# A change to a kernel

A Trainium2 kernel in raw Bass. Each change is traced through the code before it is run; then its result is given, and at the end why.

## The inputs

From the reference program:

~~~python
kernel_name = 'mk_seq_postln_d2_jaxref_r8_320b33'
~~~

The reference program's inputs, by name, type and shape:

~~~text
L0_attn_x: float32 [1, 2048, 128]
L0_attn_wq: float32 [128, 1024]
L0_attn_wk_down: float32 [128, 64]
L0_attn_wv_down: float32 [128, 64]
L0_attn_wk_up: float32 [32, 128]
L0_attn_wv_up: float32 [32, 128]
L0_attn_wo: float32 [1024, 128]
L0_ffn_w_gate: float32 [352, 128]
L0_ffn_w_up: float32 [352, 128]
L0_ffn_w_down: float32 [128, 352]
L1_attn_Wq: float32 [128, 128]
L1_attn_bq: float32 [128]
L1_attn_Wk: float32 [32, 128]
L1_attn_bk: float32 [32]
L1_attn_Wv: float32 [32, 128]
L1_attn_bv: float32 [32]
L1_attn_Wo: float32 [128, 128]
L1_attn_bo: float32 [128]
L1_ffn_gate_w: float32 [128, 8]
L1_ffn_gate_b: float32 [8]
L1_ffn_expert_w: float32 [8, 128, 128]
L1_ffn_expert_b: float32 [8, 128]
~~~

## The kernel

This version passes the check below. Parts that the changes do not touch are left out, as marked.

~~~python
import numpy as np
import concourse.bass as bass
from concourse import mybir
from contextlib import ExitStack
P = 128
T = 2048
D = 128
NT = T // P
QC = 512
NC = T // QC
QT = QC // P
HG = 4
LAT = 32
SHIFT = 3 * LAT
KR = SHIFT + 1
G0, G1 = 2, 4
HD0, HD1 = 128, 8
FF = 352
FB = 16
NE = 8
EPS = 1e-5
NEG = -1e30
VW0, VW1 = 32, 32
EXPONENT = 0x7f800000
NS = 4
NP_RING = 8
QUANT_STAGES = 11
LEAD, LEAD1 = 5 / 16, 1 / 4
QUERY_LEAD = 2 / 3
BEGUN = 4
APART = 4
EXPERTS_AT, EXPERTS_LAST = 11, 3
PARTS1 = 3 * HD1
BAND = 64
PAIRS = HG // 2
CONST_W = 3 * P + 10
def constants():
    c = np.zeros((P, CONST_W), np.float32)
    i = np.arange(P)
    c[:, 0:P] = np.eye(P)
    c[:, P:2 * P] = np.where(i[:, None] > i[None, :], NEG, 0.0)
    c[:, 2 * P:3 * P] = np.where(i[None, :] > i[:, None], NEG, 0.0)
    c[:, 3 * P:3 * P + 4] = -0.5
    c[:, 3 * P + 4] = (i % BAND) // HD1 == 1
    c[:, 3 * P + 5] = (i % BAND) // HD1 == 2
    c[:, 3 * P + 6:3 * P + 10] = (i % BAND == PARTS1)[:, None]
    return c
def build(nc, A):
    f32, f32r, bf16, u32 = mybir.dt.float32, mybir.dt.float32r, mybir.dt.bfloat16, mybir.dt.uint32
    ACT, ALU, AX = mybir.ActivationFunctionType, mybir.AluOpType, mybir.AxisListType.X
    ctx = ExitStack()
    with ctx:
        def sb(name, shape, dt=f32):
            return ctx.enter_context(nc.sbuf_tensor(name, shape, dt))
        def flat(x):
            return x.rearrange("p q d -> p (q d)")
        def sem(name):
            return ctx.enter_context(nc.semaphore(name))
        const = sb("const", [P, CONST_W])
        ident, minus_half = const[:, 0:P], const[:, 3 * P:3 * P + 4]
        low_k, low_q, ones_row = const[:, 3 * P + 4:3 * P + 5], const[:, 3 * P + 5:3 * P + 6], const[:, 3 * P + 6:3 * P + 10]
        ident_b = sb("ident_b", [P, P], bf16)
        mask_kq = sb("mask_kq", [P, P], bf16)
        mask_qk = sb("mask_qk", [P, P], bf16)
        X = sb("X", [P, NT, D])
        XT = sb("XT", [P, T])
        KO0 = sb("KO0", [KR, G0, T], f32r)
        QO = sb("QO", [KR, 3, HG, QC], f32r)
        KO1 = sb("KO1", [P, G1, T], f32r)
        Q1 = sb("Q1", [P, G1, PAIRS, QC], f32r)
        V0 = sb("V0", [P, NT, G0, VW0])
        V1 = sb("V1", [P, NT, G1, VW1])
        MP = sb("MP", [P, 4, HG, QT, NC])
        MS = sb("MS", [P, HG * QT])
        MR = sb("MR", [HG * QT, P], f32r)
        PR = sb("PR", [P, NP_RING, QC])
        OS = sb("OS", [P, 2, QC])
        OR = sb("OR", [P, QT, HG])
        ON = sb("ON", [P, QT, D])
        ONT = sb("ONT", [P, G0, QC])
        R = sb("R", [P, QT, D])
        ST = sb("ST", [P, QT, 6])
        MV = sb("MV", [P, QT, 2])
        VE = sb("VE", [P, QT])
        RS = sb("RS", [P, QT])
        wkd = sb("wkd", [P, G0 * LAT])
        wvd = sb("wvd", [P, G0 * LAT])
        wup = sb("wup", [LAT, 2, HD0])
        wupT = sb("wupT", [P, 2, LAT])
        WQF = sb("WQF", [P, G0, P])
        WK3 = sb("WK3", [P, G0, SHIFT])
        WVO = sb("WVO", [P, G0, D])
        wg = sb("wg", [P, 3, D])
        wu = sb("wu", [P, 3, D])
        wd = sb("wd", [P, FF])
        WGT = sb("WGT", [P, FF])
        WUT = sb("WUT", [P, FF])
        WDT = sb("WDT", [P, 3, D])
        NQ = QT * FF
        qa = sb("qa", [P, NQ])
        qc = sb("qc", [P, NQ])
        qs = sb("qs", [P, NQ // FB])
        qr = sb("qr", [P, NQ // FB])
        H = sb("H", [P, QT, FF])
        wq = flat(H[:, :, :])[:, 0:1024]
        wqT = qc[:, 0:1024].rearrange("p (h d) -> p h d", d=D)
        XQ = sb("XQ", [P, QT, D])
        XQT = sb("XQT", [P, QC])
        HQT = sb("HQT", [P, QT, 3, P])
        wo = HQT[:, :, :, :].rearrange("p q j d -> p (q j) d")[:, 0:8, :]
        Wq1, Wo1 = sb("Wq1", [P, D]), sb("Wo1", [P, D])
        Wkv1 = sb("Wkv1", [2 * LAT, D])
        WO1T = sb("WO1T", [P, D])
# ... lines 114 to 116 left out
        bq13, bk13 = sb("bq13", [P, PAIRS, G1]), sb("bk13", [P, G1])
        bq_low, bk_low = sb("bq_low", [P, PAIRS, G1]), sb("bk_low", [P, G1])
# ... lines 119 to 125 left out
        ACC, GWT = XQ, HQT[0:NE, :, 0, :]
        TMP = [x[:, 0:NE * D].rearrange("p (e d) -> p e d", e=NE) for x in (qa, qc)]
        OUT = V0[:, 0:2 * QT, :, :].rearrange("p (t a) g w -> p t (a g w)", a=2)
        ones = sb("ones", [P, VW0])
        more = sb("more", [P, NE, D])
        ADDED = [x[:, j * QT:(j + 1) * QT, :].rearrange("p e d -> p (e d)") for x in (ew, more) for j in range(2)]
        UNUSED = sb("UNUSED", [P, 1])
        GL = sb("GL", [P, QT, NE])
        GP = sb("GP", [P, QT, NE])
        G2 = sb("G2", [P, QT, NE])
        GM = sb("GM", [P, QT, 1])
        GS = sb("GS", [P, QT, 1])
        GW = sb("GW", [P, QT, NE])
        ps = ctx.enter_context(nc.psum_tensor("ps", [P, 8, QC], f32))
        OUT_BANKS = (4, 5)
        SCORE_BANKS = (2, 3)
        ld = {n: sem("loaded_" + n) for n in ("x", "attn0", "ffn0", "attn1", "moe", "const", "experts")}
        side_full = sem("side_full")
        side_free = [sem(f"side_free{b}") for b in range(NS)]
        shifted = sem("shifted")
        ones_set = sem("ones_set")
        heads_copied = sem("heads_copied")
        made = sem("made")
        chain = sem("chain")
        score_full = sem("score_full")
        exp_done = sem("exp_done")
        pv_done = sem("pv_done")
        added = sem("added")
        out_free = sem("out_free")
        weights_ready = sem("weights_ready")
        q_ready = sem("q_ready")
# ... lines 157 to 165 left out
        block = ctx.enter_context(nc.Block())
        def buffer_of(layer, it):
            return it % 3 if layer == 0 else it
# ... lines 169 to 172 left out
        def band_of(h):
            return slice(h % 2 * BAND, (h % 2 + 1) * BAND)
        def maxima(layer, c, g, it, chunks=None):
# ... lines 176 to 179 left out
        def keys0(c):
            return [("xT", c)] + [("k0", g, c) for g in range(G0)] + [("v0", c)]
        def outs0(c, g):
            return [("out0", b, c, g) for b in range(2)]
# ... lines 184 to 199 left out
            return out + gaps("6 6 7 6 6 1 1 1 1", [("hqT", QT - 1), ("down", c), ("norm1", c), ("x2T", c)]
                              + [("k1", g, c) for g in range(G1)] + [("v1", c)])
# ... lines 202 to 210 left out
        SIDE_BY_SIDE = (P // VW0, P // VW1)
        iters0 = [(c, g) for c in range(NC) for g in range(G0)]
        SCALE = (HD0 ** -0.5, HD1 ** -0.5)
        VO = (V0, V1)
        def by_pool(layer, c, kt):
            return layer == 0 and kt < c * QT and (kt == 0 or kt % 2 == 1)
        def added_in(c):
            return max(0, sum(by_pool(0, c, kt) for kt in range(NT)) - 1) * HG
        MADE = ("row_max", "quant_x", "quant_h", "norm1", "norm2", "gate_w")
        IN_PARTS = ("q0", "k0", "k1", "q1")
        QUANTS = ("quant_x", "quant_h", "quant_w")
        BY_VECTOR = ("norm0", "quant_w", "stats", "final") + MADE
        BY_SCALAR = ("silu", "gate_exp")
        BANKLESS = BY_VECTOR + BY_SCALAR + ("out_copy", "sum")
        ON_ACT = ("xT", "wqT", "wupT", "fold_q", "fold_o", "v0", "wgT", "wuT", "wdT", "w1T", "on0", "on1", "xq",
                  "gate", "hqT", "x2T", "x3T", "gwT", "shift")
        def key_tiles(layer, c):
            return (c + 1) * QT if layer == 0 else NT
        def first_query(layer, c, kt):
            return max(0, kt - c * QT) * P if layer == 0 else 0
        def interleave(behind, many):
# ... lines 232 to 239 left out
        def iteration(layer, c, g, beside, behind, urgent, carry, it, begun=[]):
# ... lines 241 to 337 left out
        def name_of(item):
            kind = item[0]
            if kind in ("k0", "k1", "on0", "out0", "hqT", "wqT"):
                return item[:2]
            return (kind, *item[3:]) if kind in ("q0", "q1") else (kind,)
        def needs(step):
            kind = step[0]
            if kind == "max":
                _, layer, h, q, kc, c, g, b = step
                return [("q0", b), ("k0", g)] if layer == 0 else [("q1", b, h // 2), ("k1", g)]
            return {"fold_q": [("wqT", 0), ("wqT", 1), ("wupT",)], "fold_o": [("wupT",)],
                    "k0": [("xT",)], "v0": [("xT",)], "q0": [("xT",), ("fold_q",)],
                    "on0": [("out0", 0), ("out0", 1)], "on1": [("out1",)],
                    "y0": [("on0", 0), ("on0", 1), ("fold_o",)], "y1": [("on1",), ("w1T",)],
                    "gate": [("xq",), ("wgT",)], "up": [("wuT",)], "down": [("hqT", q) for q in range(QT)] + [("wdT",)],
                    "k1": [("x2T",), ("w1T",)], "v1": [("x2T",)], "q1": [("x2T",), ("w1T",)],
                    "logits": [("x3T",)], "ebias": [("gwT",)]}.get(kind, [])
        def is_made(step):
            return step[0] in MADE and not (step[0] in QUANTS and step[-1] < QUANT_STAGES - 1)
# ... lines 357 to 362 left out
        def is_zero(value):
            return isinstance(value, int) and value == 0
        class Count:
            def __init__(self, steps):
                kinds = [s[0] for s in steps]
                self.side = sum(is_side(s) for s in steps)
                self.made = sum(is_made(s) for s in steps)
                self.units = kinds.count("scores")
                self.heads = sum(k in IN_PARTS for k in kinds)
                self.rstd = sum(k in ("y0", "down", "y1", "stats") for k in kinds)
                self.acts = sum(k in BY_SCALAR for k in kinds)
                self.logits = kinds.count("logits")
                self.added = sum(s[0] == "scores" and s[5] > 0 and by_pool(s[1], s[2], s[5]) for s in steps)
                self.outs = kinds.count("out_copy")
                self.groups = kinds.count("q0")
                self.shifts = kinds.count("shift")
                self.iterations = sum(s[0] == "scores" and s[5:] == (0, 0) for s in steps)
                self.tiles = kinds.count("sum")
# ... lines 381 to 402 left out
        def parts(engine, walk):
            walk(program, Count([]), 0)
        @block.sync
        def _(sp):
            sp.dma_start(const[:, :], A["consts"]).then_inc(ld["const"], 16)
            sp.dma_start(X[:, :, :], A["L0_attn_x"].rearrange("b (t p) d -> p (b t) d", p=P)).then_inc(ld["x"], 16)
            for dst, src in ((wq, A["L0_attn_wq"]), (wkd[:, :], A["L0_attn_wk_down"]),
                             (wvd[:, :], A["L0_attn_wv_down"]), (wup[:, 0, :], A["L0_attn_wk_up"]),
# ... lines 411 to 437 left out
            def walk(steps, n, lag):
                k, chunks, units, experts = 0, 0, 0, False
                for step in steps:
                    units += step[0] == "scores"
                    if step[0] == "products" and step[1] == 1 and not experts:
                        experts = True
                        sp.wait_ge(pv_done, NP_RING + UNITS0)
                        sp.dma_start(ew[:, :, :], A["L1_ffn_expert_w"].rearrange("e k n -> k e n")).then_inc(ld["experts"], 16)
                    if step[0] == "shift":
                        sp.wait_ge(side_free[k % NS], n.side // NS + k // NS + 2)
                        if step[1] == 0:
                            dst = QO[SHIFT:KR, step[3], :, :].rearrange("o h (q p) -> o (h q) p", p=P)
                            sp.dma_start(dst.bitcast(f32), MR[:, :].bitcast(f32)).then_inc(shifted, 64)
                        else:
                            for h in range(HG):
                                row = band_of(h).start + PARTS1
                                dst = Q1[row:row + 1, step[3], h // 2, :].rearrange("o (q p) -> o q p", p=P)
                                sp.dma_start(dst.bitcast(f32), MR[h * QT:(h + 1) * QT, :].bitcast(f32)).then_inc(shifted, 16)
                    elif step[0] == "final":
                        chunks += 1
                        sp.wait_ge(tile_out, n.chunks + chunks)
                        c = step[1]
                        to = out_v[:, c * QT:(c + 1) * QT, :] if isinstance(c, int) else out_v[:, bass.ds(c * QT, QT), :]
                        sp.dma_start(to, OUT[:, :, :]).then_inc(stored, 16)
                    k += is_side(step)
# ... lines 463 to 466 left out
        def _(pe):
            def side_item(item, n, k):
# ... lines 469 to 535 left out
                elif kind == "max":
                    layer, h, q, kc, c, g, buf = item[1:]
                    n = (q + 1) * P if kc == c else QC
                    causal = kc == c
                    last = nc.tensor.matmul(bank[:, 0:n], QO[0:SHIFT, buf, h, q * P:(q + 1) * P],
                                            KO0[0:SHIFT, g, kc * QC:kc * QC + n], start=True, stop=not causal)
                    if causal:
                        last = nc.tensor.matmul(bank[:, n - P:n], ident_b[:, :], mask_qk[:, :], start=False, stop=True)
                elif kind == "shift":
                    last = nc.tensor.transpose(bank[0:HG * QT, 0:P], MS[:, :], ident)
                elif kind in ("out0", "out1"):
# ... lines 547 to 603 left out
            def scores(step, n, u):
                _, layer, c, g, it, kt, h = step
                nb = SCORE_BANKS[layer]
                q0 = first_query(layer, c, kt)
                causal = layer == 0 and kt >= c * QT
                pe.wait_ge(exp_done, n.units + 4 + max(0, u + 1 - nb))
                dst = ps[:, 8 - nb + u % nb, :]
                if layer == 0:
                    m = nc.tensor.matmul(dst[:, q0:QC], KO0[:, g, kt * P:(kt + 1) * P], QO[:, buffer_of(0, it), h, q0:QC],
                                         start=True, stop=not causal)
                else:
                    rows = band_of(h)
                    m = nc.tensor.matmul(dst[:, :], KO1[rows, g, kt * P:(kt + 1) * P], Q1[rows, it, h // 2, :], start=True, stop=True)
                if causal:
                    m = nc.tensor.matmul(dst[:, q0:q0 + P], ident_b[:, :], mask_kq[:, :], start=False, stop=True)
                m.then_inc(score_full, 1)
            def denominators(c, kt, n, u, q0):
                last = kt == key_tiles(0, c) - 1
                if not by_pool(0, c, kt):
                    pe.wait_ge(exp_done, n.units + u + 4 + HG)
                    for h in range(HG):
                        nc.tensor.matmul(ps[h * VW0:(h + 1) * VW0, OUT_BANKS[0], q0:QC], ones[:, :], PR[:, (u + h) % NP_RING, q0:QC],
                                         start=kt == (2 if c else 0), stop=last and c == 0)
                if last and c > 0:
                    added_at[0] += added_in(c)
                    pe.wait_ge(added, n.added + added_at[0])
                    for h in range(HG):
                        nc.tensor.matmul(ps[h * VW0:(h + 1) * VW0, OUT_BANKS[0], :], ones[:, :], ADDED[h],
                                         start=False, stop=True)
            def products(step, n, u, outs):
                _, layer, c, g, it, kt, h = step
                q0 = first_query(layer, c, kt)
                if kt == 0 and h == 0 and not (layer == 0 and it == 0):
                    pe.wait_ge(out_free, n.outs + outs)
                pe.wait_ge(exp_done, n.units + u + 5)
                if layer == 0 and h == 0:
                    denominators(c, kt, n, u, q0)
                dst = ps[h * VW1:(h + 1) * VW1, OUT_BANKS[1 - layer], q0:QC]
                nc.tensor.matmul(dst, VO[layer][:, kt, g, :], PR[:, u % NP_RING, q0:QC],
                                 start=kt == 0, stop=kt == key_tiles(layer, c) - 1).then_inc(pv_done, 1)
            q_at, added_at = {}, [0]
            def walk(steps, n, lag):
                k, u, p, made_here, outs, groups, its = 0, 0, -lag, 0, 0, 0, 0
                at, made_at = {}, {}
                if not is_zero(n.side):
                    for j in range(NS):
                        pe.wait_ge(side_free[j], n.side // NS + 1)
                for step in steps:
                    kind = step[0]
                    if is_made(step):
                        made_here += 1
                        made_at[name_of_made(step)] = made_here
                    outs += kind == "out_copy"
                    if kind == "q0":
                        groups += 1
                        q_at[step[3]] = n.groups + groups
                    if kind in BANKLESS:
                        continue
                    if kind == "products":
                        products(step, n, p, outs)
                        p += 1
                        continue
                    for name in needs(step):
                        if name in at:
                            j = at[name]
                            pe.wait_ge(side_free[j % NS], n.side // NS + j // NS + 2)
                            if kind == "max":
                                del at[name]
                    if kind == "scores":
                        if step[5:] == (0, 0):
                            if is_zero(n.units) and its == 0:
                                pe.wait_ge(ones_set, 1)
                            its += 1
                            pe.wait_ge(shifted, 64 * (n.iterations + its + 1))
                        scores(step, n, u)
                        u += 1
                        continue
                    if made_for(step) is not None:
                        pe.wait_ge(made, n.made + made_at[made_for(step)])
                    if kind in ("out0", "out1"):
                        pe.wait_ge(out_free, n.outs + outs)
                    if kind == "max" and step[1] == 0 and step[7] in q_at:
                        pe.wait_ge(q_ready, q_at.pop(step[7]))
                    if step == ("wqT", 0):
                        pe.wait_ge(ld["attn0"], 16 * 6)
                        pe.wait_ge(consts_set, 1)
                        pe.wait_ge(weights_ready, 1)
                    if kind == "w1T":
                        pe.wait_ge(ld["attn1"], N_ATTN1)
                        pe.wait_ge(ld["moe"], 48)
                    if step == ("expert", 0, 0):
                        pe.wait_ge(ld["experts"], 16)
                    if kind == "wgT":
                        pe.wait_ge(weights_ready, 2)
                    side_item(step, n, k)
                    at[name_of(step)] = k
                    k += 1
            pe.wait_ge(ld["const"], 16)
            pe.wait_ge(ld["x"], 16)
            parts(pe, walk)
        @block.scalar
        def _(act):
            def copy(out, in_):
                return nc.scalar.activation(out, in_, ACT.Copy)
            def side_item(item, n, k, lag):
# ... lines 709 to 712 left out
                def full():
                    act.wait_ge(side_full, n.side + k + 1)
                if kind in IN_PARTS:
                    full()
                    if kind == "q1":
                        g, _, it, pair = item[1:]
                        i = nc.scalar.activation(Q1[:, it, pair, :], bank, ACT.Identity, bias=bq_low[:, pair, g:g + 1],
                                                 scale=low_q)
                    elif kind == "q0":
                        for h in range(HG):
                            i = copy(QO[0:LAT, item[3], h, :], bank[h * LAT:(h + 1) * LAT, :])
                    elif kind == "k0":
                        i = copy(KO0[0:SHIFT, item[1], item[2] * QC:(item[2] + 1) * QC], bank[0:SHIFT, :])
                    else:
                        i = nc.scalar.activation(KO1[:, item[1], item[2] * QC:(item[2] + 1) * QC], bank, ACT.Identity,
                                                 bias=bk_low[:, item[1]:item[1] + 1], scale=low_k)
                    i.then_inc(heads_copied, 1)
                    heads_at[0] += 1
                    if kind == "q0":
                        act.wait_ge(heads_copied, n.heads + heads_at[0])
                        copy(QO[LAT:2 * LAT, item[3], :, :], QO[0:LAT, item[3], :, :]).then_inc(q_ready, 1)
                if kind not in ON_ACT:
                    return
                full()
                if kind == "xT" or kind == "x2T":
                    i = copy(XT[:, item[1] * QC:(item[1] + 1) * QC], bank)
                elif kind == "wqT":
                    i = copy(wqT[:, 4 * item[1]:4 * item[1] + 4, :], tiles)
# ... lines 741 to 783 left out
                elif kind == "gwT":
                    i = copy(GWT, bank[0:NE, :].rearrange("e (q p) -> e q p", p=P))
                i.then_inc(free, 1)
            pv_at, gate_at, shifts_at, heads_at = [0], [0], [0], [0]
            def walk(steps, n, lag):
                k, u, logits, sums, add_of = 0, 0, 0, 0, []
                pv_at[0] = shifts_at[0] = heads_at[0] = 0
                for step in steps:
                    kind = step[0]
                    if kind == "scores":
                        _, layer, c, g, it, kt, h = step
                        q0 = first_query(layer, c, kt)
                        nb = SCORE_BANKS[layer]
                        act.wait_ge(score_full, n.units + u + 1)
                        act.wait_ge(pv_done, n.units + u + 1)
                        if u >= NP_RING and add_of[u - NP_RING]:
                            act.wait_ge(added, add_of[u - NP_RING])
                        if by_pool(layer, c, kt):
                            add_of.append(sums + (h if kt == 0 else 0) + 1)
                            sums += kt > 0
                        else:
                            add_of.append(0)
                        nc.scalar.activation(PR[:, u % NP_RING, q0:QC], ps[:, 8 - nb + u % nb, q0:QC], ACT.Exp,
                                             scale=SCALE[layer]).then_inc(exp_done, 1)
                        u += 1
                    elif kind == "products":
                        if step[5] == key_tiles(step[1], step[2]) - 1:
                            pv_at[0] = pv_seen(steps, step)
                    elif kind == "out_copy":
                        act.wait_ge(pv_done, n.units + NP_RING - lag + pv_at[0])
                        bank = OUT_BANKS[step[1] if len(step) > 2 else 0]
                        copy(OS[:, step[1] % 2, :], ps[:, bank, :]).then_inc(out_free, 1)
                    elif kind == "silu":
                        j = gate_at[0]
                        act.wait_ge(side_free[j % NS], n.side // NS + j // NS + 2)
                        nc.scalar.activation(H[:, :, :], H[:, :, :], ACT.Silu).then_inc(act_out, 1)
                    elif kind == "gate_exp":
                        act.wait_ge(logits_ready, n.logits + logits)
                        nc.scalar.activation(GP[:, :, :], GL[:, :, :], ACT.Exp).then_inc(act_out, 1)
                    elif is_side(step):
                        logits += kind == "logits"
                        if kind == "gate":
                            gate_at[0] = k
                        side_item(step, n, k, lag)
                        k += 1
# ... lines 829 to 833 left out
        def _(pool):
# ... lines 835 to 853 left out
            def rstd(n):
                pool.wait_ge(var_ready, n)
                nc.gpsimd.tensor_tensor(RS[:, :], VE[:, :], minus_half, ALU.pow).then_inc(rstd_ready, 1)
            def add_up(h, unit, sums, first):
                p = PR[:, unit % NP_RING, :]
                pool.wait_ge(exp_done, unit + 5)
                if first:
                    nc.gpsimd.tensor_tensor(ADDED[h], PR[:, (unit - HG) % NP_RING, :], p, ALU.add).then_inc(added, 1)
                else:
                    pool.wait_ge(added, sums + 1 - HG)
                    nc.gpsimd.tensor_tensor(ADDED[h], ADDED[h], p, ALU.add).then_inc(added, 1)
            def sum_experts(q, links):
                t = TMP[q % 2]
                for w in (4, 2, 1):
                    links = links + 1
                    nc.gpsimd.tensor_tensor(t[:, 0:w, :], t[:, 0:w, :], t[:, w:2 * w, :], ALU.add).then_inc(pool_chain, 1)
                    pool.wait_ge(pool_chain, links)
                nc.gpsimd.tensor_tensor(ACC[:, q, :], ACC[:, q, :], t[:, 0, :], ALU.add).then_inc(summed, 1)
                return links
            def walk(steps, n, lag):
                k, rs, tiles, units, sums = 0, 0, 0, 0, 0
                for step in steps:
                    kind = step[0]
                    if kind == "scores":
                        _, layer, c, g, it, kt, h = step
                        if by_pool(layer, c, kt):
                            if kt == 1 and h == 0:
                                pool.wait_ge(pv_done, NP_RING + n.units + units - HG)
                            if kt > 0:
                                add_up(h, n.units + units, n.added + sums, kt == 1)
                                sums += 1
                        units += 1
                    if kind in ("y0", "y1", "down", "stats"):
                        rs += 1
                        rstd(n.rstd + rs)
                    if kind in ("expert", "ebias"):
                        last = k
                    if kind == "sum":
                        pool.wait_ge(side_free[last % NS], n.side // NS + last // NS + 2)
                        sum_experts(step[1], 3 * (n.tiles + tiles))
                        tiles += 1
                    k += is_side(step)
# ... lines 896 to 899 left out
        def _(dve):
            v = nc.vector
            S = {"links": 0}
            def link(ins):
                S["links"] += 1
                ins.then_inc(chain, 1)
                dve.wait_ge(chain, S["links"])
# ... lines 907 to 949 left out
                for q in range(QT):
                    i = v.tensor_scalar(out[:, q, :], src[:, q, :], MV[:, q, 0:1], RS[:, q:q + 1], ALU.subtract, ALU.mult)
                return i
            def tails(dst, bank, bias):
                return v.scalar_tensor_tensor(dst, bank, bias, dst.bitcast(f32), ALU.add, ALU.subtract)
            def chunk_of(c):
                return X[:, c * QT:(c + 1) * QT, :] if isinstance(c, int) else X[:, bass.ds(c * QT, QT), :]
            def gate_weights(acts):
                bc = lambda x: x.broadcast_to([P, QT, NE])
                dve.wait_ge(act_out, acts)
                link(v.tensor_reduce(GS[:, :, :], GP[:, :, :], AX, ALU.add))
                link(v.reciprocal(GM[:, :, :], GS[:, :, :]))
                link(v.tensor_tensor(G2[:, :, :], GP[:, :, :], bc(GM[:, :, :]), ALU.mult))
                link(v.scalar_tensor_tensor(GW[:, :, :], G2[:, :, :], 0.1, G2[:, :, :], ALU.is_ge, ALU.mult))
                link(v.tensor_reduce(GS[:, :, :], GW[:, :, :], AX, ALU.add))
                link(v.scalar_tensor_tensor(GM[:, :, :], GS[:, :, :], 0.0, GS[:, :, :], ALU.is_equal, ALU.add))
                link(v.reciprocal(GS[:, :, :], GM[:, :, :]))
                return v.tensor_tensor(GW[:, :, :], GW[:, :, :], bc(GS[:, :, :]), ALU.mult)
            def side_item(item, n, k, cnt):
                kind = item[0]
                if kind in ON_ACT:
                    return
                bank, free = ps[:, k % NS, :], side_free[k % NS]
                tiles = bank.rearrange("p (q d) -> p q d", d=D)
                dve.wait_ge(side_full, n.side + k + 1)
                if kind in IN_PARTS:
                    dve.wait_ge(heads_copied, n.heads + cnt.heads)
                if kind == "q0":
                    for h in range(HG):
                        q = QO[:, item[3], h, :]
                        i = v.tensor_tensor(q[2 * LAT:SHIFT, :], bank[h * LAT:(h + 1) * LAT, :], q[0:LAT, :].bitcast(f32), ALU.subtract)
                    i.then_inc(free, 1)
                elif kind == "k0":
                    dst = KO0[LAT:2 * LAT, item[1], item[2] * QC:(item[2] + 1) * QC]
                    v.tensor_tensor(dst, bank[LAT:2 * LAT, :], dst.bitcast(f32), ALU.subtract).then_inc(free, 1)
                elif kind == "k1":
                    tails(KO1[:, item[1], item[2] * QC:(item[2] + 1) * QC], bank, bk13[:, item[1]:item[1] + 1]).then_inc(free, 1)
                elif kind == "q1":
                    g, _, it, pair = item[1:]
                    tails(Q1[:, it, pair, :], bank, bq13[:, pair, g:g + 1]).then_inc(free, 1)
                elif kind == "v1":
                    for g in range(G1):
                        i = v.tensor_tensor(V1[:, item[1] * QT:(item[1] + 1) * QT, g, 0:HD1],
                                            bank[:, 0:P].rearrange("p (t g l) -> p t g l", t=QT, g=G1)[:, :, g, :],
                                            bv_b[:, g * HD1:(g + 1) * HD1].unsqueeze(1).broadcast_to([P, QT, HD1]), ALU.add)
                    i.then_inc(free, 1)
                elif kind == "max":
                    _, layer, h, q, kc, c, g, buf = item
                    w = (q + 1) * P if layer == 0 and kc == c else QC
                    v.tensor_reduce(MP[:, buf, h, q, kc:kc + 1], bank[:, 0:w], AX, ALU.max).then_inc(free, 1)
                elif kind == "up":
                    q = item[1]
                    if q == 0:
                        dve.wait_ge(act_out, n.acts + cnt.acts)
                    v.tensor_tensor(H[:, q, :], H[:, q, :], bank[:, 0:FF], ALU.mult).then_inc(free, 1)
                elif kind == "pad":
                    v.tensor_copy(UNUSED[:, :], bank[:, 0:1]).then_inc(free, 1)
                else:
                    chunk_item(item, bank, tiles, free, n, cnt)
# ... lines 1009 to 1100 left out
            def walk(steps, n, lag):
                if not is_zero(n.side):
                    dve.sem_clear(chain)
                    S["links"] = 0
                cnt = Count([])
                k, own, own_kind = 0, None, ""
                for step in steps:
                    kind = step[0]
                    if kind in ("scores", "products", "out_copy"):
                        continue
                    if kind in IN_PARTS:
                        cnt.heads += 1
                    if kind == "q0":
                        cnt.groups += 1
                    if kind in BY_SCALAR:
                        cnt.acts += 1
                        continue
                    if kind == "sum":
                        cnt.tiles += 1
                        continue
                    mine = kind not in ON_ACT
                    if kind in QUANTS and step[-1] > 0:
                        bankless(step, n, cnt)
                        continue
                    if mine and own is not None and not (kind == "max" and own_kind == "max"):
                        dve.wait_ge(side_free[own % NS], n.side // NS + own // NS + 2)
                        own = None
                    if kind in BANKLESS:
                        if kind == "final":
                            cnt.chunks += 1
                        bankless(step, n, cnt)
                    if is_side(step):
                        side_item(step, n, k, cnt)
                        if kind not in ON_ACT:
                            own, own_kind = k, kind
                        k += 1
                    if kind in ("y0", "y1", "down", "stats"):
                        cnt.rstd += 1
                if own is not None:
                    dve.wait_ge(side_free[own % NS], n.side // NS + own // NS + 2)
            dve.wait_ge(ld["const"], 16)
            dve.wait_ge(consts_set, 1)
            v.tensor_copy(ident_b[:, :], ident)
            v.tensor_copy(mask_kq[:, :], const[:, P:2 * P])
            v.tensor_copy(mask_qk[:, :], const[:, 2 * P:3 * P])
            dve.wait_ge(ld["attn0"], 16 * 6)
            for g in range(G0):
                for r in range(3):
# ... lines 1149 to 1151 left out
_INS = ['L0_attn_x', 'L0_attn_wq', 'L0_attn_wk_down', 'L0_attn_wv_down', 'L0_attn_wk_up', 'L0_attn_wv_up',
# ... lines 1153 to 1155 left out
def kernel(**inputs):
# ... lines 1157 to 1161 left out
    A = {name: nc.dram_tensor("in_" + name, a.shape, mybir.dt.from_np(a.dtype), kind="ExternalInput").ap()
         for name, a in arrays.items()}
    A["out"] = nc.dram_tensor("result", (1, T, D), mybir.dt.float32, kind="ExternalOutput").ap()
# ... lines 1165 to 1168 left out
~~~

## The check

Each version is built for the chip and then run in the instruction-level simulator with its race detector on. The run must end, and the outputs must be finite and agree with the reference within bounds. A version can fail by a data race, a semaphore race, a deadlock, NaN or inf, wrong values, a read of memory that it has not written, or a refusal by the build. The simulator fills memory that was never written with NaN and refuses most reads of bytes that still belong to an earlier tile. The race detector takes semaphore waits and drains, with what follows from them, as order. Queue order serves between TensorE's matmuls and transposes, except in the row-tile case below; on another engine it does not order a compute instruction's write after an earlier compute instruction's read, whatever the distance. It also counts as data races, when nothing orders them, two engines on one PSUM bank and 32-partition quadrant, reads included; two matmuls from different row tiles of one tiling mode into one bank and quadrant; and two Pool instructions in which different Q7 cores both read or both write the same 16 partitions, the cores being counted from each operand's start partition. A wait on an engine's compute instruction covers its earlier compute instructions. Most reads of SBUF or PSUM bytes last written under another tensor's name are refused, padding included.

## Change 1, to the kernel above

~~~diff
--- before.py
+++ after.py
@@ -20,6 +20,7 @@
 NE = 8
 EPS = 1e-5
 NEG = -1e30
+LOWEST = -3e38
 VW0, VW1 = 32, 32
 EXPONENT = 0x7f800000
 NS = 4
@@ -33,17 +34,16 @@
 PARTS1 = 3 * HD1
 BAND = 64
 PAIRS = HG // 2
-CONST_W = 3 * P + 10
+CONST_W = P + 10
 def constants():
-    c = np.zeros((P, CONST_W), np.float32)
+    c = np.zeros((P, CONST_W + P), np.float32)
     i = np.arange(P)
     c[:, 0:P] = np.eye(P)
-    c[:, P:2 * P] = np.where(i[:, None] > i[None, :], NEG, 0.0)
-    c[:, 2 * P:3 * P] = np.where(i[None, :] > i[:, None], NEG, 0.0)
-    c[:, 3 * P:3 * P + 4] = -0.5
-    c[:, 3 * P + 4] = (i % BAND) // HD1 == 1
-    c[:, 3 * P + 5] = (i % BAND) // HD1 == 2
-    c[:, 3 * P + 6:3 * P + 10] = (i % BAND == PARTS1)[:, None]
+    c[:, P:P + 4] = -0.5
+    c[:, P + 4] = (i % BAND) // HD1 == 1
+    c[:, P + 5] = (i % BAND) // HD1 == 2
+    c[:, P + 6:CONST_W] = (i % BAND == PARTS1)[:, None]
+    c[:, CONST_W:] = np.where(i[None, :] > i[:, None], NEG, 0.0)
     return c
 def build(nc, A):
     f32, f32r, bf16, u32 = mybir.dt.float32, mybir.dt.float32r, mybir.dt.bfloat16, mybir.dt.uint32
@@ -57,11 +57,10 @@
         def sem(name):
             return ctx.enter_context(nc.semaphore(name))
         const = sb("const", [P, CONST_W])
-        ident, minus_half = const[:, 0:P], const[:, 3 * P:3 * P + 4]
-        low_k, low_q, ones_row = const[:, 3 * P + 4:3 * P + 5], const[:, 3 * P + 5:3 * P + 6], const[:, 3 * P + 6:3 * P + 10]
+        ident, minus_half = const[:, 0:P], const[:, P:P + 4]
+        low_k, low_q, ones_row = const[:, P + 4:P + 5], const[:, P + 5:P + 6], const[:, P + 6:P + 10]
         ident_b = sb("ident_b", [P, P], bf16)
-        mask_kq = sb("mask_kq", [P, P], bf16)
-        mask_qk = sb("mask_qk", [P, P], bf16)
+        mask_qk = sb("mask_qk", [P, QC], bf16)
         X = sb("X", [P, NT, D])
         XT = sb("XT", [P, T])
         KO0 = sb("KO0", [KR, G0, T], f32r)
@@ -83,15 +82,12 @@
         MV = sb("MV", [P, QT, 2])
         VE = sb("VE", [P, QT])
         RS = sb("RS", [P, QT])
-        wkd = sb("wkd", [P, G0 * LAT])
         wvd = sb("wvd", [P, G0 * LAT])
-        wup = sb("wup", [LAT, 2, HD0])
-        wupT = sb("wupT", [P, 2, LAT])
         WQF = sb("WQF", [P, G0, P])
         WK3 = sb("WK3", [P, G0, SHIFT])
         WVO = sb("WVO", [P, G0, D])
-        wg = sb("wg", [P, 3, D])
-        wu = sb("wu", [P, 3, D])
+        wgu = sb("wgu", [P, 6, D])
+        wg, wu = wgu[:, 0:3, :], wgu[:, 3:6, :]
         wd = sb("wd", [P, FF])
         WGT = sb("WGT", [P, FF])
         WUT = sb("WUT", [P, FF])
@@ -103,11 +99,16 @@
         qr = sb("qr", [P, NQ // FB])
         H = sb("H", [P, QT, FF])
         wq = flat(H[:, :, :])[:, 0:1024]
+        wkd = flat(H[:, :, :])[:, 1024:1024 + G0 * LAT]
         wqT = qc[:, 0:1024].rearrange("p (h d) -> p h d", d=D)
         XQ = sb("XQ", [P, QT, D])
         XQT = sb("XQT", [P, QC])
         HQT = sb("HQT", [P, QT, 3, P])
-        wo = HQT[:, :, :, :].rearrange("p q j d -> p (q j) d")[:, 0:8, :]
+        spare = HQT[:, :, :, :].rearrange("p q j d -> p (q j) d")
+        wo = spare[:, 0:8, :]
+        wup = spare[0:LAT, 8:10, :]
+        wupT = spare[:, 10, 0:2 * LAT].rearrange("p (j l) -> p j l", l=LAT)
+        WHOLE = (sb("WHOLE", [P, QC])[:, :], flat(wgu[:, 0:QC // D, :]))
         Wq1, Wo1 = sb("Wq1", [P, D]), sb("Wo1", [P, D])
         Wkv1 = sb("Wkv1", [2 * LAT, D])
         WO1T = sb("WO1T", [P, D])
@@ -139,17 +140,19 @@
         ps = ctx.enter_context(nc.psum_tensor("ps", [P, 8, QC], f32))
         OUT_BANKS = (4, 5)
         SCORE_BANKS = (2, 3)
-        ld = {n: sem("loaded_" + n) for n in ("x", "attn0", "ffn0", "attn1", "moe", "const", "experts")}
+        ld = {n: sem("loaded_" + n) for n in ("x", "attn0", "ffn0", "attn1", "moe", "const", "masks", "experts")}
         side_full = sem("side_full")
         side_free = [sem(f"side_free{b}") for b in range(NS)]
         shifted = sem("shifted")
         ones_set = sem("ones_set")
         heads_copied = sem("heads_copied")
+        tailed = sem("tailed")
         made = sem("made")
         chain = sem("chain")
         score_full = sem("score_full")
         exp_done = sem("exp_done")
         pv_done = sem("pv_done")
+        clipped = sem("clipped")
         added = sem("added")
         out_free = sem("out_free")
         weights_ready = sem("weights_ready")
@@ -212,18 +215,27 @@
         iters0 = [(c, g) for c in range(NC) for g in range(G0)]
         SCALE = (HD0 ** -0.5, HD1 ** -0.5)
         VO = (V0, V1)
+        def diagonal(layer, c, kt):
+            return layer == 0 and kt >= c * QT
         def by_pool(layer, c, kt):
             return layer == 0 and kt < c * QT and (kt == 0 or kt % 2 == 1)
         def added_in(c):
             return max(0, sum(by_pool(0, c, kt) for kt in range(NT)) - 1) * HG
         MADE = ("row_max", "quant_x", "quant_h", "norm1", "norm2", "gate_w")
-        IN_PARTS = ("q0", "k0", "k1", "q1")
+        IN_PARTS = ("q0", "k0")
+        BY_POOL = ("q1", "k1")
         QUANTS = ("quant_x", "quant_h", "quant_w")
         BY_VECTOR = ("norm0", "quant_w", "stats", "final") + MADE
         BY_SCALAR = ("silu", "gate_exp")
         BANKLESS = BY_VECTOR + BY_SCALAR + ("out_copy", "sum")
         ON_ACT = ("xT", "wqT", "wupT", "fold_q", "fold_o", "v0", "wgT", "wuT", "wdT", "w1T", "on0", "on1", "xq",
-                  "gate", "hqT", "x2T", "x3T", "gwT", "shift")
+                  "gate", "hqT", "x2T", "x3T", "gwT", "shift") + BY_POOL
+        def of_parts(item):
+            g, c = item[1:3]
+            if item[0] == "k1":
+                return (KO1[:, g, c * QC:(c + 1) * QC], bk13[:, g:g + 1], bk_low[:, g:g + 1], low_k)
+            it, pair = item[3:]
+            return (Q1[:, it, pair, :], bq13[:, pair, g:g + 1], bq_low[:, pair, g:g + 1], low_q)
         def key_tiles(layer, c):
             return (c + 1) * QT if layer == 0 else NT
         def first_query(layer, c, kt):
@@ -369,10 +381,12 @@
                 self.made = sum(is_made(s) for s in steps)
                 self.units = kinds.count("scores")
                 self.heads = sum(k in IN_PARTS for k in kinds)
+                self.tails = sum(k in BY_POOL for k in kinds)
                 self.rstd = sum(k in ("y0", "down", "y1", "stats") for k in kinds)
                 self.acts = sum(k in BY_SCALAR for k in kinds)
                 self.logits = kinds.count("logits")
                 self.added = sum(s[0] == "scores" and s[5] > 0 and by_pool(s[1], s[2], s[5]) for s in steps)
+                self.clips = sum(s[0] == "scores" and diagonal(s[1], s[2], s[5]) for s in steps)
                 self.outs = kinds.count("out_copy")
                 self.groups = kinds.count("q0")
                 self.shifts = kinds.count("shift")
@@ -404,7 +418,8 @@
             walk(program, Count([]), 0)
         @block.sync
         def _(sp):
-            sp.dma_start(const[:, :], A["consts"]).then_inc(ld["const"], 16)
+            sp.dma_start(const[:, :], A["consts"][:, 0:CONST_W]).then_inc(ld["const"], 16)
+            sp.dma_start(qa[:, 0:P], A["consts"][:, CONST_W:]).then_inc(ld["masks"], 16)
             sp.dma_start(X[:, :, :], A["L0_attn_x"].rearrange("b (t p) d -> p (b t) d", p=P)).then_inc(ld["x"], 16)
             for dst, src in ((wq, A["L0_attn_wq"]), (wkd[:, :], A["L0_attn_wk_down"]),
                              (wvd[:, :], A["L0_attn_wv_down"]), (wup[:, 0, :], A["L0_attn_wk_up"]),
@@ -536,11 +551,8 @@
                 elif kind == "max":
                     layer, h, q, kc, c, g, buf = item[1:]
                     n = (q + 1) * P if kc == c else QC
-                    causal = kc == c
                     last = nc.tensor.matmul(bank[:, 0:n], QO[0:SHIFT, buf, h, q * P:(q + 1) * P],
-                                            KO0[0:SHIFT, g, kc * QC:kc * QC + n], start=True, stop=not causal)
-                    if causal:
-                        last = nc.tensor.matmul(bank[:, n - P:n], ident_b[:, :], mask_qk[:, :], start=False, stop=True)
+                                            KO0[0:SHIFT, g, kc * QC:kc * QC + n], start=True, stop=True)
                 elif kind == "shift":
                     last = nc.tensor.transpose(bank[0:HG * QT, 0:P], MS[:, :], ident)
                 elif kind in ("out0", "out1"):
@@ -605,22 +617,22 @@
                 _, layer, c, g, it, kt, h = step
                 nb = SCORE_BANKS[layer]
                 q0 = first_query(layer, c, kt)
-                causal = layer == 0 and kt >= c * QT
                 pe.wait_ge(exp_done, n.units + 4 + max(0, u + 1 - nb))
                 dst = ps[:, 8 - nb + u % nb, :]
                 if layer == 0:
                     m = nc.tensor.matmul(dst[:, q0:QC], KO0[:, g, kt * P:(kt + 1) * P], QO[:, buffer_of(0, it), h, q0:QC],
-                                         start=True, stop=not causal)
+                                         start=True, stop=True)
                 else:
                     rows = band_of(h)
                     m = nc.tensor.matmul(dst[:, :], KO1[rows, g, kt * P:(kt + 1) * P], Q1[rows, it, h // 2, :], start=True, stop=True)
-                if causal:
-                    m = nc.tensor.matmul(dst[:, q0:q0 + P], ident_b[:, :], mask_kq[:, :], start=False, stop=True)
                 m.then_inc(score_full, 1)
             def denominators(c, kt, n, u, q0):
                 last = kt == key_tiles(0, c) - 1
                 if not by_pool(0, c, kt):
-                    pe.wait_ge(exp_done, n.units + u + 4 + HG)
+                    if diagonal(0, c, kt):
+                        pe.wait_ge(clipped, n.clips + clips_at[0] + HG)
+                    else:
+                        pe.wait_ge(exp_done, n.units + u + 4 + HG)
                     for h in range(HG):
                         nc.tensor.matmul(ps[h * VW0:(h + 1) * VW0, OUT_BANKS[0], q0:QC], ones[:, :], PR[:, (u + h) % NP_RING, q0:QC],
                                          start=kt == (2 if c else 0), stop=last and c == 0)
@@ -635,16 +647,20 @@
                 q0 = first_query(layer, c, kt)
                 if kt == 0 and h == 0 and not (layer == 0 and it == 0):
                     pe.wait_ge(out_free, n.outs + outs)
-                pe.wait_ge(exp_done, n.units + u + 5)
+                if diagonal(layer, c, kt):
+                    clips_at[0] += 1
+                    pe.wait_ge(clipped, n.clips + clips_at[0])
+                else:
+                    pe.wait_ge(exp_done, n.units + u + 5)
                 if layer == 0 and h == 0:
                     denominators(c, kt, n, u, q0)
                 dst = ps[h * VW1:(h + 1) * VW1, OUT_BANKS[1 - layer], q0:QC]
                 nc.tensor.matmul(dst, VO[layer][:, kt, g, :], PR[:, u % NP_RING, q0:QC],
                                  start=kt == 0, stop=kt == key_tiles(layer, c) - 1).then_inc(pv_done, 1)
-            q_at, added_at = {}, [0]
+            q_at, added_at, clips_at = {}, [0], [0]
             def walk(steps, n, lag):
                 k, u, p, made_here, outs, groups, its = 0, 0, -lag, 0, 0, 0, 0
-                at, made_at = {}, {}
+                at, made_at, tails_at, tails = {}, {}, {}, 0
                 if not is_zero(n.side):
                     for j in range(NS):
                         pe.wait_ge(side_free[j], n.side // NS + 1)
@@ -664,7 +680,11 @@
                         p += 1
                         continue
                     for name in needs(step):
-                        if name in at:
+                        if name in tails_at:
+                            pe.wait_ge(tailed, tails_at[name])
+                            if kind == "max":
+                                del tails_at[name]
+                        elif name in at:
                             j = at[name]
                             pe.wait_ge(side_free[j % NS], n.side // NS + j // NS + 2)
                             if kind == "max":
@@ -696,7 +716,11 @@
                     if kind == "wgT":
                         pe.wait_ge(weights_ready, 2)
                     side_item(step, n, k)
-                    at[name_of(step)] = k
+                    if kind in BY_POOL:
+                        tails += 1
+                        tails_at[name_of(step)] = tails
+                    else:
+                        at[name_of(step)] = k
                     k += 1
             pe.wait_ge(ld["const"], 16)
             pe.wait_ge(ld["x"], 16)
@@ -714,18 +738,11 @@
                     act.wait_ge(side_full, n.side + k + 1)
                 if kind in IN_PARTS:
                     full()
-                    if kind == "q1":
-                        g, _, it, pair = item[1:]
-                        i = nc.scalar.activation(Q1[:, it, pair, :], bank, ACT.Identity, bias=bq_low[:, pair, g:g + 1],
-                                                 scale=low_q)
-                    elif kind == "q0":
+                    if kind == "q0":
                         for h in range(HG):
                             i = copy(QO[0:LAT, item[3], h, :], bank[h * LAT:(h + 1) * LAT, :])
-                    elif kind == "k0":
+                    else:
                         i = copy(KO0[0:SHIFT, item[1], item[2] * QC:(item[2] + 1) * QC], bank[0:SHIFT, :])
-                    else:
-                        i = nc.scalar.activation(KO1[:, item[1], item[2] * QC:(item[2] + 1) * QC], bank, ACT.Identity,
-                                                 bias=bk_low[:, item[1]:item[1] + 1], scale=low_k)
                     i.then_inc(heads_copied, 1)
                     heads_at[0] += 1
                     if kind == "q0":
@@ -734,7 +751,15 @@
                 if kind not in ON_ACT:
                     return
                 full()
-                if kind == "xT" or kind == "x2T":
+                if kind in BY_POOL:
+                    t = tails_at[0]
+                    if t >= len(WHOLE):
+                        act.wait_ge(tailed, t + 1 - len(WHOLE))
+                    dst, bias, low_bias, low = of_parts(item)
+                    nc.scalar.activation(WHOLE[t % len(WHOLE)], bank, ACT.Identity, bias=bias)
+                    i = nc.scalar.activation(dst, bank, ACT.Identity, bias=low_bias, scale=low)
+                    tails_at[0] += 1
+                elif kind == "xT" or kind == "x2T":
                     i = copy(XT[:, item[1] * QC:(item[1] + 1) * QC], bank)
                 elif kind == "wqT":
                     i = copy(wqT[:, 4 * item[1]:4 * item[1] + 4, :], tiles)
@@ -784,7 +809,7 @@
                 elif kind == "gwT":
                     i = copy(GWT, bank[0:NE, :].rearrange("e (q p) -> e q p", p=P))
                 i.then_inc(free, 1)
-            pv_at, gate_at, shifts_at, heads_at = [0], [0], [0], [0]
+            pv_at, gate_at, shifts_at, heads_at, tails_at = [0], [0], [0], [0], [0]
             def walk(steps, n, lag):
                 k, u, logits, sums, add_of = 0, 0, 0, 0, []
                 pv_at[0] = shifts_at[0] = heads_at[0] = 0
@@ -862,6 +887,11 @@
                 else:
                     pool.wait_ge(added, sums + 1 - HG)
                     nc.gpsimd.tensor_tensor(ADDED[h], ADDED[h], p, ALU.add).then_inc(added, 1)
+            nothing = nc.gpsimd.to_reg(0.0)
+            def clip(unit, q0):
+                block = PR[:, unit % NP_RING, q0:q0 + P]
+                pool.wait_ge(exp_done, unit + 5)
+                nc.gpsimd.affine_select(block, block, [[1, P]], ALU.is_ge, nothing, base=0, channel_multiplier=-1).then_inc(clipped, 1)
             def sum_experts(q, links):
                 t = TMP[q % 2]
                 for w in (4, 2, 1):
@@ -871,11 +901,13 @@
                 nc.gpsimd.tensor_tensor(ACC[:, q, :], ACC[:, q, :], t[:, 0, :], ALU.add).then_inc(summed, 1)
                 return links
             def walk(steps, n, lag):
-                k, rs, tiles, units, sums = 0, 0, 0, 0, 0
+                k, rs, tiles, tails, units, sums = 0, 0, 0, 0, 0, 0
                 for step in steps:
                     kind = step[0]
                     if kind == "scores":
                         _, layer, c, g, it, kt, h = step
+                        if diagonal(layer, c, kt):
+                            clip(n.units + units, first_query(layer, c, kt))
                         if by_pool(layer, c, kt):
                             if kt == 1 and h == 0:
                                 pool.wait_ge(pv_done, NP_RING + n.units + units - HG)
@@ -888,6 +920,12 @@
                         rstd(n.rstd + rs)
                     if kind in ("expert", "ebias"):
                         last = k
+                    if kind in BY_POOL:
+                        pool.wait_ge(side_free[k % NS], n.side // NS + k // NS + 2)
+                        dst = of_parts(step)[0]
+                        nc.gpsimd.tensor_tensor(dst, WHOLE[tails % len(WHOLE)], dst.bitcast(f32),
+                                                ALU.subtract).then_inc(tailed, 1)
+                        tails += 1
                     if kind == "sum":
                         pool.wait_ge(side_free[last % NS], n.side // NS + last // NS + 2)
                         sum_experts(step[1], 3 * (n.tiles + tiles))
@@ -950,8 +988,6 @@
                 for q in range(QT):
                     i = v.tensor_scalar(out[:, q, :], src[:, q, :], MV[:, q, 0:1], RS[:, q:q + 1], ALU.subtract, ALU.mult)
                 return i
-            def tails(dst, bank, bias):
-                return v.scalar_tensor_tensor(dst, bank, bias, dst.bitcast(f32), ALU.add, ALU.subtract)
             def chunk_of(c):
                 return X[:, c * QT:(c + 1) * QT, :] if isinstance(c, int) else X[:, bass.ds(c * QT, QT), :]
             def gate_weights(acts):
@@ -982,11 +1018,6 @@
                 elif kind == "k0":
                     dst = KO0[LAT:2 * LAT, item[1], item[2] * QC:(item[2] + 1) * QC]
                     v.tensor_tensor(dst, bank[LAT:2 * LAT, :], dst.bitcast(f32), ALU.subtract).then_inc(free, 1)
-                elif kind == "k1":
-                    tails(KO1[:, item[1], item[2] * QC:(item[2] + 1) * QC], bank, bk13[:, item[1]:item[1] + 1]).then_inc(free, 1)
-                elif kind == "q1":
-                    g, _, it, pair = item[1:]
-                    tails(Q1[:, it, pair, :], bank, bq13[:, pair, g:g + 1]).then_inc(free, 1)
                 elif kind == "v1":
                     for g in range(G1):
                         i = v.tensor_tensor(V1[:, item[1] * QT:(item[1] + 1) * QT, g, 0:HD1],
@@ -996,7 +1027,11 @@
                 elif kind == "max":
                     _, layer, h, q, kc, c, g, buf = item
                     w = (q + 1) * P if layer == 0 and kc == c else QC
-                    v.tensor_reduce(MP[:, buf, h, q, kc:kc + 1], bank[:, 0:w], AX, ALU.max).then_inc(free, 1)
+                    if layer == 0 and kc == c:
+                        v.tensor_tensor_reduce(bank[:, 0:w], bank[:, 0:w], mask_qk[:, QC - w:QC], 1.0, LOWEST, ALU.add, ALU.max,
+                                               MP[:, buf, h, q, kc:kc + 1]).then_inc(free, 1)
+                    else:
+                        v.tensor_reduce(MP[:, buf, h, q, kc:kc + 1], bank[:, 0:w], AX, ALU.max).then_inc(free, 1)
                 elif kind == "up":
                     q = item[1]
                     if q == 0:
@@ -1141,8 +1176,9 @@
             dve.wait_ge(ld["const"], 16)
             dve.wait_ge(consts_set, 1)
             v.tensor_copy(ident_b[:, :], ident)
-            v.tensor_copy(mask_kq[:, :], const[:, P:2 * P])
-            v.tensor_copy(mask_qk[:, :], const[:, 2 * P:3 * P])
+            dve.wait_ge(ld["masks"], 16)
+            v.memset(mask_qk[:, 0:QC - P], 0.0)
+            link(v.tensor_copy(mask_qk[:, QC - P:QC], qa[:, 0:P]))
             dve.wait_ge(ld["attn0"], 16 * 6)
             for g in range(G0):
                 for r in range(3):
~~~

### Trace

1. Hunks in order.
- `LOWEST`; `const` shrinks to P+10 columns, the mask becomes the last P columns of the DRAM constants.
- `mask_kq` goes; `mask_qk` becomes [P, QC] bf16.
- `wkd` moves into `H`, `wup` and `wupT` into `HQT`; `wg`, `wu` become halves of `wgu`; `WHOLE` is one new tile plus `wgu[:, 0:4, :]`.
- Semaphores `masks`, `tailed`, `clipped`; `diagonal`, `BY_POOL`, `of_parts`, counters.
- Sync: a second DMA loads the mask into `qa[:, 0:P]`.
- PE: mask matmuls removed; waits on `clipped` and `tailed`.
- ACT: `q1`/`k1` write `WHOLE` and `dst`, then free the bank.
- Pool: `clip` on `PR`; subtraction into `dst`.
- DVE: `tails` removed; diagonal maxima by `tensor_tensor_reduce`; `mask_qk` built at start.

2. Layout. `H` flat is 4·352 = 1408 columns; `wq` takes 0:1024, `wkd` 1024:1088. `spare` has 12 rows: `wo` 0:8, `wup` 8:10, `wupT` 10. All disjoint and in bounds. Net SBUF change: const −1024, masks +512, small weights −1536, `WHOLE` +2048 bytes, so zero. Later writers of `H` and `HQT` (`gate`, `hqT`) sit in left-out lines; `quantise`, `iteration`, `steps0` and `steps1` are left out as well.

3. Mask staging. Could `qa` be overwritten before it is copied? DVE waits `ld["masks"]` 16, and `link(...)` holds later DVE work until the copy ends; that wait also covers the memset. With q=0, w=128, `mask_qk[:, 384:512]` is the triangle; with q=3, w=512, zeros on 0:384 and the triangle last. The triangle masks key > query, matching a [query, key] bank. The reduce has one PSUM tensor input and an fp32 write into PSUM, both legal per the Trainium skill, "PSUM — Partial Sum Buffer". The bank is freed by that same instruction.

4. Does dropping the score mask change the values? Before, masked scores got −1e30 ahead of `ACT.Exp`. Now Exp sees score − (causal maximum) for future keys, which can be positive. fp32 overflows past 88 after `SCALE` = 128^−0.5, a raw gap near 1000. The input magnitudes are not printed; this stays a small NaN risk. `clip` keeps j − p ≥ 0, query ≥ key in the [key, query] block at `q0:q0+P`, and fills 0: the causal rule.

5. `clipped` counts. Pool increments once per diagonal unit in scores order: 16 per iteration, 8 iterations, 128 in all. `clip` waits `exp_done >= unit + 5`, the same value `add_up` uses for that unit's Exp (offset 4).
- c=0, kt=0, h=0: `clips_at` = 1, wait 1; `by_pool` is false since kt < 0 fails; `denominators` waits `clips_at[0] + HG` = 5.
- The denominators read units u..u+3, whose clips are numbers 1..4. `clips_at[0]` was already incremented, so the wait is one too high. The old line, `u + 4 + HG`, equals (u+3)+5 and was exact.
- Middle, c=0, kt=3, h=0 of iteration 0: `clips_at` = 13, wait 17; clip 17 is the first unit of iteration (0,1), four units ahead.

6. Can the extra clip arrive? For c=1, g=0: clips before are 32, diagonal tiles kt=4..7 give 33..48. At kt=7, h=0: `clips_at` = 45, wait 49. Clip 49 is iteration (1,1), kt=4, h=0. That lies 4 + 16 = 20 units after the current unit u. Its Exp needs `act.wait_ge(pv_done, n.units + u + 1)`; with the offset `NP_RING` in `pv_done`, Exp of unit v needs products of unit v − 8 complete. For v = u+20 that is products u+12, queued on PE behind the blocked wait at products u. PE waits on Pool, Pool on ACT, ACT on PE. The cycle does not depend on the left-out ordering: the ring of 8 forbids it.

7. The last trip: c=3, g=1, kt=15, h=0 has `clips_at` = 125 and waits 129, while only 128 increments exist. That wait is unmeetable as well, but step 6 comes first. For c=0 every unit is diagonal, so the extra clip is unit u+4; whether its scores are issued before products u depends on the lag in `iteration`. At (0,1), kt=3 the wait is 29+4 = 33, which is c=1, g=0, kt=4: again 4 + 16 = 20 units ahead. So the hang comes already in the second iteration, correcting step 6 on where it is first met.

8. `PR` ordering before that point. Exp write, then clip (`exp_done`), then PE reads (`clipped`), then the next Exp into the slot (`pv_done`, incremented by a matmul issued after the `clipped` wait). Input and output of `affine_select` start at partition 0, so each Q7 core keeps its 16 partitions. Neighbouring clips touch different ring slots; a clip of the same slot 8 units later follows through `exp_done` and `pv_done`. `add_up` reads only kt < c·QT units, never clipped ones. This chain is closed.

9. `q1`/`k1` path. ACT writes `WHOLE[t % 2]` and `dst`, and the second activation increments `free`, covering the first. Pool waits the same `side_free` value, subtracts, increments `tailed`. For t=2 ACT waits `tailed >= 1`, the reader of slot 0. PE waits `tailed` by name in place of `side_free`. `whole − dst` equals the old `(bank + bias) − dst`. `WHOLE[1]` overwrites `wg` and a third of `wu`; the first write is t=1, a `k1` of chunk 0 after `down`, whose `needs` include `wdT`, so it follows the weight transposes if these are issued in order. `k1` of chunk 0 needs both groups of c=0 attended, so it lies behind the hang of step 7. The removed DVE `tails` took their `heads_copied` waits with them, and `cnt.heads` on DVE and `heads_at` on ACT follow the new `IN_PARTS`.

10. Build. `affine_select` on Pool touches SBUF only; its output is plain fp32. Pool writes a float32r destination in the subtraction; the Trainium skill does not say whether Pool may do so, nor how `tensor_tensor_reduce` takes its arguments. A refusal there would come first, but no printed line shows one.

11. Weighing. The over-count in `pe.wait_ge(clipped, n.clips + clips_at[0] + HG)` is certain on every schedule: at the last diagonal tile of iteration (0,1) PE asks for clip 33, whose Exp needs products PE has not yet issued. A build refusal (step 10) and an Exp overflow (step 4) are possible but unsupported by the printed lines; the layer-1 changes are never reached. The forecast is a deadlock.

Verdict before the run: it deadlocks (chance of passing: 3 in 100).

### Result

The version deadlocked.

~~~text
DeadlockException: Deadlock detected!
simulate(): machine quiescent with 45 timeline(s) still parked — deadlock:
  core 0 I-10140: parked on SemWait { wait: SyncWait { sync_type: semaphore, id: 121, ant_name: Some("pv_done"), wait_mode: sem_ge_imm, wait_value: Some(40), wait_reg: None }, receive_overhead_ns: 8 }
  core 0 I-101: parked on SemWait { wait: SyncWait { sync_type: semaphore, id: 112, ant_name: Some("side_free3"), wait_mode: sem_ge_imm, wait_value: Some(35), wait_reg: None }, receive_overhead_ns: 0 }
  core 0 I-14778: parked on SemWait { wait: SyncWait { sync_type: semaphore, id: 121, ant_name: Some("pv_done"), wait_mode: sem_ge_imm, wait_value: Some(40), wait_reg: None }, receive_overhead_ns: 8 }
  core 0 I-15852: parked on SemWait { wait: SyncWait { sync_type: semaphore, id: 108, ant_name: Some("side_full"), wait_mode: sem_ge_imm, wait_value: Some(105), wait_reg: None }, receive_overhead_ns: 7 }
  core 0 I-679: parked on SemWait { wait: SyncWait { sync_type: semaphore, id: 122, ant_name: Some("clipped"), wait_mode: sem_ge_imm, wait_value: Some(33), wait_reg: None }, receive_overhead_ns: 29 }
[cut]
~~~

## Trying a fix

Steps 5 to 7 found it: `clips_at[0]` already counts unit u when `denominators` adds `HG`. The message's `clipped` wait for 33 is step 7's 29 + 4 at (0,1), kt=3, and the two `pv_done` waits for 40 fit the Exp ring standing behind it. Units u to u+3 need only `HG - 1` more.

~~~diff
--- before.py
+++ after.py
@@ -631,5 +631,5 @@
                 if not by_pool(0, c, kt):
                     if diagonal(0, c, kt):
-                        pe.wait_ge(clipped, n.clips + clips_at[0] + HG)
+                        pe.wait_ge(clipped, n.clips + clips_at[0] + HG - 1)
                     else:
                         pe.wait_ge(exp_done, n.units + u + 4 + HG)
~~~

At kt=3 of (0,1) the wait becomes 32, the clip of unit u+3, and at the last tile 128, which exists. The ring of 8 permits u+3. What remains was hidden by the hang: Exp overflow on unmasked future scores, `WHOLE[1]` over `wgu` in relation to left-out readers, and a Pool wait on a side bank in the layer-1 order. None is shown at fault by printed lines, so a pass is likelier than not. Chance of passing: 72 in 100.

The patched version passed the check.

The pass confirms that `HG - 1` cures the fault: PE still waits for the clip of unit u+3, the last block read. It was not run on a chip. The try's "fit the Exp ring" is false: with `pv_done` at 36, the first blocked Exp, unit 36, would ask for 37. The value 40 is Pool's `NP_RING + n.units + units - HG` (8 + 36 − 4) and likely ACT's `out_copy` (8 + 32), whose `pv_seen` is left out.

## Why change 1 failed

The rule comes from the code: Pool increments `clipped` once per diagonal unit, so the wait has to reach the clip of the last block read, and a wait for a later clip is safe from a hang only where that clip needs nothing queued behind the wait. The run shows both: the same one too many at the earlier diagonal tiles was met, and 33 was not. Before the change the wait value was formed from `u`, which `walk` raises (`p += 1`) after `products` returns, so `u + 4 + HG` was exact. The counts are fixed in the code, so a chip would hang in the same way; the Trainium skill, "Debugging Trainium Hangs", names unsatisfiable semaphore waits as a cause.

The trace in hindsight. Steps 5 and 7 decided it and hold. Step 6 first placed the cycle at a later iteration, which step 7 corrected. Step 6 rested on the `NP_RING` credit in `pv_done`, and step 9 on the order of weight transposes, both set in left-out lines. The run reached the simulator, which settles the build doubt of step 10. The patched version differs from the failing one in the wait alone, so the `WHOLE[1]` overlap (step 9) causes no failure in the simulator. Step 4's NaN risk, which the try repeats, did not show in the patched version's pass.

To carry over. When a wait moves to a new semaphore with a running counter, check whether the counter is incremented before the wait value is formed. Recount it at the last counted unit before a stretch without increments, where one too many can need work queued behind the wait on the same engine.
